# A change to a kernel

A Trainium2 kernel in Tile for eight cores. Each change is traced through the code before it is run; then its result is given, and at the end why.

## The inputs

From the reference program:

~~~python
kernel_name = 'mk_perceiver_d1_seqx_r2_49ff15'
~~~

The reference program's inputs, by name, type and shape, before any split over the cores:

~~~text
x: bfloat16 [1, 512, 512]
ctx_768: bfloat16 [1, 8192, 384]
L0_xattn_Wq: bfloat16 [512, 1024]
L0_xattn_Wk: bfloat16 [384, 1024]
L0_xattn_Wv: bfloat16 [384, 1024]
L0_xattn_Wo: bfloat16 [1024, 512]
L0_xattn_bo: bfloat16 [512]
L0_attn_Wq: bfloat16 [512, 512]
L0_attn_Wk: bfloat16 [512, 512]
L0_attn_Wv: bfloat16 [512, 512]
L0_attn_Wo: bfloat16 [512, 512]
L0_ffn_router_w: bfloat16 [512, 8]
L0_ffn_w_in: bfloat16 [8, 512, 512]
L0_ffn_b_in: bfloat16 [8, 512]
L0_ffn_w_out: bfloat16 [8, 512, 512]
L0_ffn_b_out: bfloat16 [8, 512]
~~~

## The kernel

This version passes the check below. Lines that stand in the diff are not repeated here, as marked.

~~~python
import math
import ml_dtypes
import numpy as np
import concourse.bass as bass
import concourse.tile as tile
from concourse import mybir
BF = mybir.dt.bfloat16
F32 = mybir.dt.float32
ACT = mybir.ActivationFunctionType
ALU = mybir.AluOpType
GROUPS = [list(range(8))]
NC = 8
EPS = 1e-5
BIG = 3.0e38
def input_shard_spec():
    ax = ("core_a", "core_b", "hbm")
    return {
        "x": (None, ax, None),
        "ctx_768": (None, ax, None),
        "L0_attn_Wq": (ax, None),
        "L0_attn_Wk": (ax, None),
        "L0_attn_Wv": (ax, None),
        "L0_attn_Wo": (ax, None),
    }
def _tables():
    bf = ml_dtypes.bfloat16
    cst = np.zeros((128, 272), np.float32)
    cst[:, 0:128] = np.eye(128)
    for r in range(8):
        for xx in range(16):
            cst[16 * r + xx, 128 + xx] = 1.0
    cst[:, 144:272] = 1.0
    inv = (1.0 / 10000.0 ** (np.arange(0, 32, 2, dtype=np.float32) / np.float32(32))).astype(np.float32)
    pos = np.arange(512, dtype=np.float32)
    fr = np.outer(pos, inv).astype(np.float32)
    cos, sin = np.cos(fr), np.sin(fr)
    rope = np.zeros((8, 128, 4, 64), np.float32)
    sc = -1.0 / math.sqrt(32.0)
    for d in range(128):
        j = d % 32
        f = j % 16
        sg = -1.0 if j < 16 else 1.0
        for r in range(8):
            p = slice(64 * r, 64 * r + 64)
            rope[r, d, 0] = cos[p, f]
            rope[r, d, 1] = sg * sin[p, f]
            rope[r, d, 2] = cos[p, f] * sc
            rope[r, d, 3] = sg * sin[p, f] * sc
    mask = np.zeros((8, 128, 4, 8, 16), np.float32)
    t, r, xx = np.meshgrid(np.arange(4), np.arange(8), np.arange(16), indexing="ij")
    tok = 64 * r + 16 * t + xx
    for c in range(8):
        for i in range(128):
            mask[c, i] = np.where(tok > 64 * c + i % 64, BIG, 0.0)
    return cst.astype(bf), rope.reshape(8, 128, 256), mask.reshape(8, 128, 512).astype(bf)
class Kernel:
    def __init__(self, tc, ins, outs):
        self.tc, self.nc, self.ins, self.outs = tc, tc.nc, ins, outs
    def load(self):
        nc, sp, ins = self.nc, self.sp, self.ins
        cst, rope, mask = _tables()
        cst_d = nc.inline_tensor(cst, name="cst_tab")
        rope_d = nc.inline_tensor(rope, name="rope_tab")
# ... lines 64 to 69 stand in the diff
        A.dma_start(out=self.cst[:], in_=cst_d[:, :])
        self.ctx = [sp.tile([128, 4, 384], BF, tag="cx", name=f"ctx{i}", bufs=2) for i in range(2)]
        cv = ins["ctx_768"][0].rearrange("(k p) c -> p k c", p=128)
        wqv = ins["L0_xattn_Wq"][:, :].rearrange("(c p) n -> p c n", p=128)
        wkv = ins["L0_xattn_Wk"][:, :].rearrange("(c p) n -> p c n", p=128)
        wvv = ins["L0_xattn_Wv"][:, :].rearrange("(c p) n -> p c n", p=128)
        self.wq = sp.tile([128, 4, 1024], BF, tag="wq", name="wq")
        self.wk = [sp.tile([128, 3, n], BF, name=f"wk{n}") for n in (256, 768)]
        self.wv = [sp.tile([128, 3, n], BF, name=f"wv{n}") for n in (256, 768)]
        A.dma_start(out=self.wq[:, :, 0:512], in_=wqv[:, :, 0:512])
        S.dma_start(out=self.ctx[0][:], in_=cv[:, 0:4, :])
# ... lines 81 to 92 stand in the diff
        S.dma_start(out=self.rope[:].rearrange("p a b -> p (a b)"), in_=rope_d[bass.ds(pid, 1), :, :].rearrange("o p f -> (o p) f"))
        self.mask = sp.tile([128, 512], BF, name="mask")
        S.dma_start(out=self.mask[:], in_=mask_d[bass.ds(pid, 1), :, :].rearrange("o p f -> (o p) f"))
        self.wrb = sp.tile([128, 4, 8], BF, name="wrb")
        S.dma_start(out=self.wrb[:], in_=ins["L0_ffn_router_w"][:, :].rearrange("(c p) n -> p c n", p=128))
        self.bin = sp.tile([128, 512], BF, name="bin")
        nc.gpsimd.memset(self.bin[:], 0.0)
        S.dma_start(out=self.bin[0:8, :], in_=ins["L0_ffn_b_in"][:, :])
        self.bout = sp.tile([128, 512], BF, name="bout")
        nc.gpsimd.memset(self.bout[:], 0.0)
        S.dma_start(out=self.bout[0:8, :], in_=ins["L0_ffn_b_out"][:, :])
        self.wo = sp.tile([128, 8, 512], BF, name="wo")
        self.win = [sp.tile([128, 4, 512], BF, name=f"win{e}") for e in range(8)]
        self.wout = [sp.tile([128, 4, 512], BF, name=f"wout{e}") for e in range(6)]
        wov = ins["L0_xattn_Wo"][:, :].rearrange("(c p) n -> p c n", p=128)
        self.bulk = [(self.wo[:, 0:4, :], wov[:, 0:4, :]), (self.wo[:, 4:8, :], wov[:, 4:8, :])]
        self.bulk += [(self.win[e][:], ins["L0_ffn_w_in"][e].rearrange("(c p) n -> p c n", p=128)) for e in range(8)]
        self.bulk += [(self.wout[e][:], ins["L0_ffn_w_out"][e].rearrange("(c p) n -> p c n", p=128)) for e in range(6)]
        self.ident = self.cst[:, 0:128]
        self.sel = self.cst[:, 128:144]
        self.mhalf = sp.tile([128, 1], F32, name="mhalf")
        nc.gpsimd.memset(self.mhalf[:], -0.5)
        self.id32 = sp.tile([64, 64], F32, name="id32")
        nc.gpsimd.tensor_copy(self.id32[:], self.cst[0:64, 0:64])
        self.wr = sp.tile([128, 4, 8], F32, name="wr")
        nc.gpsimd.tensor_copy(self.wr[:], self.wrb[:])
    def late_weights(self):
        w = self.sp.tile([128, 2, 4, 512], BF, tag="wq", name="wout67")
        for e in (6, 7):
            self.wout.append(w[:, e - 6])
            self.bulk.append((w[:, e - 6], self.ins["L0_ffn_w_out"][e].rearrange("(c p) n -> p c n", p=128)))
    def load_bulk(self, behind):
        if not self.bulk:
            return
        dst, src = self.bulk.pop(0)
        d = self.nc.sync.dma_start(out=dst, in_=src)
        self.after(d, behind)
    def after(self, late, early):
        self.tc.add_manual_dep(late.ins, early.ins.name, mybir.DependencyInfo(mybir.DependencyClass.Sync, mybir.DependencyReason.DATA), reason="paced load")
    def wcol(self, w, c, j):
        return w[0][:, c, 128 * j : 128 * j + 128] if j < 2 else w[1][:, c, 128 * j - 256 : 128 * j - 128]
# ... lines 134 to 158 stand in the diff
        xt = sp.tile([128, 4, 64], BF, name=f"xt{tag}")
        nc.vector.tensor_copy(xt[:].rearrange("p c t -> p (c t)"), ps[:, 0:256])
        if not fp32:
            return xt
        x32 = sp.tile([128, 4, 64], F32, name=f"x32{tag}")
        nc.scalar.copy(x32[:].rearrange("p c t -> p (c t)"), ps[:, 0:256])
# ... lines 165 to 203 stand in the diff
        ps = self.kvbank(BF)
        for g in range(2):
            for c in range(4):
                o = (4 * g + c) * 128
                nc.tensor.transpose(ps[:, o : o + 128], self.aw[:, g, 128 * c : 128 * c + 128], self.ident)
        nc.vector.tensor_copy(wt[:, 0].rearrange("p c o -> p (c o)"), ps[:, 0:512])
        nc.vector.tensor_copy(wt[:, 1].rearrange("p c o -> p (c o)"), ps[:, 512:1024])
        dv = self.wt[:].rearrange("p g c w (r o) -> p g (c w) r o", r=8)
        sv = wt[:].rearrange("p g c (w o) -> p g (c w) o", w=2)
# ... lines 213 to 224 stand in the diff
        for c in range(3):
            nc.tensor.matmul(ps[:], lhsT=self.wcol(self.wk, c, j), rhs=self.ctxT[i][:, c, :], start=c == 0, stop=c == 2)
        self.KT[j, i] = self.sp.tile([128, 512], BF, tag=f"KT{i}", name=f"KT{i}", bufs=2)
        nc.vector.tensor_copy(self.KT[j, i][:], ps[:])
    def proj_v(self, j, i, ps=None):
        nc = self.nc
        ps = self.kvbank() if ps is None else ps
        for k in range(4):
            for c in range(3):
                nc.tensor.matmul(ps[:, 128 * k : 128 * k + 128], lhsT=self.ctxT[i][:, c, 128 * k : 128 * k + 128], rhs=self.wcol(self.wv, c, j), start=c == 0, stop=c == 2)
        self.V[j, i] = self.sp.tile([128, 4, 2, 65], BF, tag=f"V{i}", name=f"V{i}", bufs=2)
        nc.gpsimd.memset(self.V[j, i][:, :, :, 64:65], 1.0)
        nc.vector.tensor_copy(self.V[j, i][:, :, :, 0:64], ps[:].rearrange("p (k a d) -> p k a d", k=4, a=2))
    def alloc_kv(self):
        sp = self.sp
        self.KT, self.V = {}, {}
        self.recv = [sp.tile([128, 4, 256], BF, name=f"recv{j}") for j in range(8)]
        self.wt = sp.tile([128, 2, 4, 2, 512], BF, tag="wt", name="wtall")
        self.wrot = sp.tile([128, 4, 2, 512], BF, name="wrot")
        self.OT = [sp.tile([128, 64], BF, name=f"OT{j}") for j in range(8)]
    def qk(self, u):
        nc = self.nc
        j, hq, kp = u // 8, (u // 4) % 2, u % 4
        s = self.sbank()
        for i in range(2):
            k = 2 * kp + i
            for a in range(2):
                p = slice(64 * a, 64 * a + 64)
                q = self.qall[j // 4][p, :, 64 * (j % 4) + 32 * hq : 64 * (j % 4) + 32 * hq + 32].rearrange("p r (t x) -> p t r x", t=2)
                nc.tensor.matmul(s[:, a, 256 * i : 256 * i + 256], lhsT=self.KT[j, k // 4][p, 128 * (k % 4) : 128 * (k % 4) + 128], rhs=q, start=True, stop=True)
        P = self.sp.tile([128, 2, 512], BF, tag="P", name="P", bufs=4)
        self.exps[u] = nc.scalar.activation(out=P[:], in_=s[:], func=ACT.Exp, scale=0.125)
        self.P[u] = P
    def pv(self, u, cc):
        nc = self.nc
        j, hq, kp = u // 8, (u // 4) % 2, u % 4
        if kp == 0:
            self.O = self.obank()
        P, O = self.P.pop(u), self.O
        for i in range(2):
            k = 2 * kp + i
            for a in range(2):
                for t in range(2):
                    o = 65 * (2 * t + a)
                    nc.tensor.matmul(O[:, o : o + 65], lhsT=P[:, a, 256 * i + 128 * t : 256 * i + 128 * t + 128], rhs=self.V[j, k // 4][:, k % 4, a, :], start=(k == 0 and a == 0 and t == 0), stop=(k == 7), skip_group_check=True)
        if kp == 3:
            if hq == 0:
                self.osb = self.sp.tile([128, 4, 4, 64], BF, tag="osb", name="osb", bufs=2)
            osb = self.osb
            ov = O[:, 0:260].rearrange("p (t a f) -> p t a f", t=2, a=2)
            nc.vector.tensor_copy(osb[:, 2 * hq : 2 * hq + 2, 0:2, :], ov[:, :, :, 0:64])
            nc.vector.tensor_copy(osb[:, 2 * hq : 2 * hq + 2, 2:4, :], ov[:, :, :, 64:65].to_broadcast([128, 2, 2, 64]))
            if hq == 1:
                inc = cc.remote_dma_broadcast_einops(self.recv[j][:], osb[:].rearrange("p t a f -> p t (a f)"), remote_sem=cc.sems[j], rearrange="R (S p) t f -> S (R p) t f")
                cc.wait_inc(cc.sems[j], inc, acquire=[self.recv[j][:]])
    def combine(self, j):
        nc = self.nc
        ps = self.kvbank()
        r = self.recv[j]
        for g in (1, 0):
            for t in range(4):
                nc.tensor.matmul(ps[:, 64 * g + 16 * t : 64 * g + 16 * t + 16], lhsT=r[:, t, 128 * g : 128 * g + 128], rhs=self.sel, start=True, stop=True)
        rinv = self.sp.tile([128, 64], F32, tag="rinv", name="rinv", bufs=2)
        if True:
            cb = self.sp.tile([128, 128], F32, tag="comb", name="comb", bufs=2)
            nc.vector.tensor_copy(cb[:], ps[:, 0:128])
            nc.vector.reciprocal(rinv[:], cb[:, 64:128])
            nc.vector.tensor_tensor(self.OT[j][:], cb[:, 0:64], rinv[:], op=ALU.mult)
# ... lines 293 to 350 stand in the diff
        self.wo_mm(7)
        self.x1 = self.sp.tile([64, 512], F32, tag="x1", name="x1")
        nc.scalar.copy(self.x1[:], self.wops[0:64, :])
# ... lines 354 to 409 stand in the diff
        def pv(n):
            a, b = n // 2, n % 2
            v = vall[:].rearrange("p t (b u a d) -> p t b u a d", b=2, u=2, a=4)
            for t in range(4):
                nc.tensor.matmul(O[:, 64 * n : 64 * n + 64], lhsT=PT[n][:, 128 * t : 128 * t + 128], rhs=v[:, t, b, :, a, :], start=t == 0, stop=t == 3)
        def norm(lo, hi):
            nc.vector.reciprocal(R[:, 2 * lo : 2 * hi], L[:, 2 * lo : 2 * hi])
            ov = O[:].rearrange("p (a b f) -> p b a f", a=4, b=2)
            rv = R[:].rearrange("p (a b) -> p b a", b=2)
            for u in range(2):
                p = slice(64 * u, 64 * u + 64)
# ... lines 421 to 468 stand in the diff
        nc.vector.max(out=top[:], in_=lg[0:64, 0:8])
        nm = sp.tile([64, 1], F32, name="nm")
        nc.vector.tensor_scalar(nm[:], top[:, 0:1], -1.0, None, ALU.mult)
        ex = sp.tile([64, 8], F32, name="ex")
        es = sp.tile([64, 1], F32, name="es")
        nc.scalar.activation(out=ex[:], in_=lg[0:64, 0:8], func=ACT.Exp, bias=nm[:], accum_out=es[:])
        mk = sp.tile([64, 8], F32, name="mk")
        nc.vector.scalar_tensor_tensor(out=mk[:], in0=lg[0:64, 0:8], scalar=top[:, 1:2], in1=ex[:], op0=ALU.is_ge, op1=ALU.mult)
        er = sp.tile([64, 1], F32, name="er")
# ... lines 478 to 508 stand in the diff
                    for u in range(2):
                        e = 2 * b + u
                        for d in range(4):
# ... lines 512 to 520 stand in the diff
    def expert_in(self, b, xt, H):
        nc = self.nc
        for u in range(2):
            e = 2 * b + u
            for d in range(4):
                o = H[:, 256 * u + 64 * d : 256 * u + 64 * d + 64]
                nc.tensor.matmul(o, lhsT=self.bin[:, 128 * d : 128 * d + 128], rhs=self.ident[:, e : e + 1].to_broadcast([128, 64]), start=True, stop=False)
                for c in range(4):
                    nc.tensor.matmul(o, lhsT=self.win[e][:, c, 128 * d : 128 * d + 128], rhs=xt[:, c, :], start=False, stop=c == 3)
    def expert_act(self, b, H, Gs):
        nc, sp = self.nc, self.sp
        hg = sp.tile([128, 2, 4, 64], BF, tag="hg", name="hg", bufs=2)
        nc.scalar.activation(out=hg[:].rearrange("p e d i -> p (e d i)"), in_=H, func=ACT.Gelu_apprx_tanh)
        hh = sp.tile([128, 2, 4, 64], BF, tag="P", name="hh", bufs=4)
        for u in range(2):
            nc.vector.tensor_tensor(hh[:, u], hg[:, u], Gs[:, 2 * b + u, :].unsqueeze(1).to_broadcast([128, 4, 64]), op=ALU.mult)
# ... lines 537 to 553 stand in the diff
                self.moe()
def kernel(tc: tile.TileContext, ins: dict, outs: list) -> None:
    Kernel(tc, ins, outs).run()
~~~

## The check

Each version is built for the chip and then run in the instruction-level simulator with its race detector on. The run must end, and the outputs must be finite and agree with the reference within bounds. A version can fail by a data race, a semaphore race, a deadlock, NaN or inf, wrong values, a read of memory that it has not written, or a refusal by the build. The simulator fills memory that was never written with NaN and refuses most reads of bytes that still belong to an earlier tile. Tile gives a tile its slot at its first write; tiles of one tag take their slots in the order in which the code first writes them, while other ready work may be reordered; a deadlock over slots is found when the kernel is built.

## Change 1, to the kernel above

~~~diff
--- before.py
+++ after.py
@@ -64,6 +64,8 @@
         mask_d = nc.inline_tensor(mask, name="mask_tab")
         S, A = nc.sync, nc.scalar
         pid = nc.sync.partition_id()
+        self.junk = sp.tile([128, 512], BF, tag="vs", name="junk")
+        nc.vector.memset(self.junk[:], 0.0)
         self.x0 = sp.tile([64, 512], BF, name="x0")
         S.dma_start(out=self.x0[:], in_=ins["x"][0])
         self.cst = sp.tile([128, 272], BF, name="cst")
@@ -81,12 +83,12 @@
         A.dma_start(out=self.wk[0][:], in_=wkv[:, :, 0:256])
         S.dma_start(out=self.ctx[1][:], in_=cv[:, 4:8, :])
         A.dma_start(out=self.wv[0][:], in_=wvv[:, :, 0:256])
-        S.dma_start(out=self.wq[:, :, 512:1024], in_=wqv[:, :, 512:1024])
         S.dma_start(out=self.wk[1][:], in_=wkv[:, :, 256:1024])
         S.dma_start(out=self.wv[1][:], in_=wvv[:, :, 256:1024])
         self.aw = sp.tile([128, 2, 512], BF, name="aw")
         for k, n in enumerate(("Wq", "Wk", "Wv", "Wo")):
             S.dma_start(out=self.aw[64 * (k % 2) : 64 * (k % 2) + 64, k // 2, :], in_=ins[f"L0_attn_{n}"][:, :])
+        S.dma_start(out=self.wq[:, :, 512:1024], in_=wqv[:, :, 512:1024])
         self.bo = sp.tile([64, 512], BF, name="bo")
         S.dma_start(out=self.bo[:], in_=ins["L0_xattn_bo"][:].unsqueeze(0).to_broadcast([64, 512]))
         self.rope = sp.tile([128, 4, 64], F32, name="rope")
@@ -134,25 +136,30 @@
     def kvbank(self, dt=F32):
         return self.pp.tile([128, 512 if dt is F32 else 1024], dt, tag="kv", name="kvb", bufs=1)
     def sbank(self):
-        return self.pp.tile([128, 2, 512], F32, tag="s", name="sb", bufs=3)
+        return self.ps.tile([128, 2, 512], F32, tag="s", name="sb", bufs=3)
     def obank(self):
         return self.pp.tile([128, 512], F32, tag="o", name="ob", bufs=1)
-    def layernorm(self, src, tag, fp32=False, bank=None, fill=0):
+    def bank(self):
+        return self.ps.tile([128, 512], F32, tag="b", name="bk", bufs=6)
+    def warm(self, n, d):
+        for _ in range(n):
+            self.nc.tensor.matmul(d, lhsT=self.junk[:, 0:128], rhs=self.junk[:], start=True, stop=True)
+    def layernorm(self, src, tag, fp32=False, sb=None, fill=0):
         nc, sp = self.nc, self.sp
         st = sp.tile([64, 6], F32, name=f"st{tag}")
         nc.vector.bn_stats(out=st[:], in_=src)
         mv = sp.tile([64, 2], F32, name=f"mv{tag}")
         nc.vector.bn_aggr(out=mv[:], in_=st[:])
-        rs = sp.tile([64, 1], F32, name=f"rs{tag}")
         ve = sp.tile([64, 1], F32, name=f"ve{tag}")
         nc.vector.tensor_scalar(ve[:], mv[:, 1:2], EPS, None, ALU.add)
+        rs = sp.tile([64, 1], F32, name=f"rs{tag}")
         nc.gpsimd.tensor_tensor(rs[:], ve[:], self.mhalf[0:64, :], op=ALU.pow)
         dt = F32 if fp32 else BF
         xn = sp.tile([64, 512], dt, tag="xf" if fp32 else "xn", name=f"xn{tag}")
-        nc.vector.tensor_scalar(xn[:], src, mv[:, 0:1], rs[:], ALU.subtract, ALU.mult)
+        nc.vector.tensor_scalar(xn[:], src if sb is None else sb, mv[:, 0:1], rs[:], ALU.subtract, ALU.mult)
         if fill:
-            self.warm(fill)
-        ps = self.kvbank(dt)
+            self.warm(fill, self.obank()[:])
+        ps = self.obank()[:] if fp32 else self.obank()[:].bitcast(BF)
         ident = self.id32[:] if fp32 else self.ident[0:64, 0:64]
         for c in range(4):
             nc.tensor.transpose(ps[:, 64 * c : 64 * c + 64], xn[:, 128 * c : 128 * c + 128], ident)
@@ -165,39 +172,29 @@
         return xt, x32
     def front(self):
         nc, sp = self.nc, self.sp
-        xt = self.layernorm(self.x0[:], "a")
-        self.qall = []
-        ps = self.sbank()
-        for h in range(2):
-            for d in range(4):
-                for c in range(4):
-                    nc.tensor.matmul(ps[:, h, 64 * d : 64 * d + 64], lhsT=self.wq[:, c, 512 * h + 128 * d : 512 * h + 128 * d + 128], rhs=xt[:, c, :], start=c == 0, stop=c == 3)
-            qm = sp.tile([128, 256], BF, name=f"qm{h}")
-            nc.vector.tensor_copy(qm[:], ps[:, h, 0:256])
-            qa = sp.tile([128, 8, 256], BF, name=f"qall{h}")
-            self.allgather(qa[:], qm[:])
-            self.qall.append(qa)
-    def ctx_transpose(self):
+        self.qm = [sp.tile([128, 256], BF, name=f"qm{h}") for h in range(2)]
+        self.qall = [sp.tile([128, 8, 256], BF, tag=f"qall{h}", name=f"qall{h}") for h in range(2)]
+        self.xta = self.layernorm(self.x0[:], "a", fill=10)
+    def proj_q(self, h, cc):
+        nc = self.nc
+        ps = self.kvbank()
+        for d in range(4):
+            for c in range(4):
+                nc.tensor.matmul(ps[:, 64 * d : 64 * d + 64], lhsT=self.wq[:, c, 512 * h + 128 * d : 512 * h + 128 * d + 128], rhs=self.xta[:, c, :], start=c == 0, stop=c == 3)
+        nc.vector.tensor_copy(self.qm[h][:], ps[:, 0:256])
+        inc = cc.remote_dma_broadcast_einops(self.qall[h][:], self.qm[h][:], remote_sem=cc.sems[10 + h], repeat="R p f -> S p R f")
+        cc.wait_inc(cc.sems[10 + h], inc, acquire=[self.qall[h][:]])
+    def ctx_transpose(self, i):
         nc, sp = self.nc, self.sp
-        self.ctxT = [sp.tile([128, 3, 512], BF, name=f"ctxT{i}") for i in range(2)]
-        for i in range(2):
+        self.ctxT[i] = sp.tile([128, 3, 512], BF, name=f"ctxT{i}")
+        for c in range(3):
             ps = self.sbank()[:].rearrange("p a n -> p (a n)").bitcast(BF)
-            for c in range(3):
-                for k in range(4):
-                    o = 512 * c + 128 * k
-                    nc.tensor.transpose(ps[:, o : o + 128], self.ctx[i][:, k, 128 * c : 128 * c + 128], self.ident)
-                if c % 2 == 0:
-                    nc.vector.tensor_copy(self.ctxT[i][:, c, :], ps[:, 512 * c : 512 * c + 512])
-                else:
-                    nc.scalar.copy(self.ctxT[i][:, c, :], ps[:, 512 * c : 512 * c + 512])
-    def exchange(self, dst, src, **kw):
-        tc = self.tc
-        with tc.collective(replica_groups=GROUPS, shared_outs=[dst], sems=1) as cc:
-            (recv,) = cc.sems
-            inc = cc.remote_dma_broadcast_einops(dst, src, remote_sem=recv, **kw)
-            cc.wait_inc(recv, inc, acquire=[dst])
-    def allgather(self, dst, src):
-        self.exchange(dst, src, repeat="R p f -> S p R f")
+            for k in range(4):
+                nc.tensor.transpose(ps[:, 128 * k : 128 * k + 128], self.ctx[i][:, k, 128 * c : 128 * c + 128], self.ident)
+            if c % 2 == 0:
+                nc.vector.tensor_copy(self.ctxT[i][:, c, :], ps[:, 0:512])
+            else:
+                nc.scalar.copy(self.ctxT[i][:, c, :], ps[:, 0:512])
     def weights_exchange(self, cc):
         nc, sp = self.nc, self.sp
         wt = sp.tile([128, 2, 4, 128], BF, name="wtl")
@@ -213,12 +210,10 @@
         for h in range(2):
             inc = cc.remote_dma_broadcast_einops(dv[:, h], sv[:, h], remote_sem=cc.sems[8 + h], repeat="R p m o -> S p m R o")
             cc.wait_inc(cc.sems[8 + h], inc, acquire=[self.wt[:, h]])
-    def rotated_weights(self):
-        for c in range(4):
-            sv = self.wt[:, 0, c].rearrange("p w (h u j) -> p (w h) u j", u=2, j=16)
-            dv = self.wrot[:, c].rearrange("p w (h u j) -> p (w h) u j", u=2, j=16)
-            for u in range(2):
-                self.nc.gpsimd.tensor_copy(dv[:, :, u, :], sv[:, :, 1 - u, :])
+    def rotated_weights(self, c, u):
+        sv = self.wt[:, 0, c].rearrange("p w (h u j) -> p (w h) u j", u=2, j=16)
+        dv = self.wrot[:, c].rearrange("p w (h u j) -> p (w h) u j", u=2, j=16)
+        self.nc.vector.tensor_copy(dv[:, :, u, :], sv[:, :, 1 - u, :])
     def proj_k(self, j, i, ps=None):
         nc = self.nc
         ps = self.kvbank() if ps is None else ps
@@ -293,58 +288,59 @@
     def cross(self):
         nc, tc = self.nc, self.tc
         self.exps, self.P = {}, {}
-        for f in (self.proj_k, self.proj_v):
-            b = self.sbank()
+        self.ctxT = [None, None]
+        shared = [r[:] for r in self.recv] + [self.wt[:]] + [q[:] for q in self.qall]
+        with tc.collective(replica_groups=GROUPS, shared_outs=shared, sems=12) as cc:
+            self.proj_q(0, cc)
             for i in range(2):
-                f(0, i, b[:, i, :])
-        with tc.collective(replica_groups=GROUPS, shared_outs=[r[:] for r in self.recv] + [self.wt[:]], sems=10) as cc:
-            with tc.manual_schedule(engines={mybir.EngineType.PE}):
-                self.qk(0)
-                for s in range(32):
-                    j, r = s // 4, s % 4
-                    for u in (2 * s + 1, 2 * s + 2):
-                        if u < 64:
-                            self.qk(u)
-                    if r == 0 and j > 1:
-                        self.combine(j - 2)
-                    if s == 30:
-                        self.combine(6)
-                    if s > 0:
-                        self.pv(2 * s - 1, cc)
-                    if j < 7:
-                        (self.proj_k if r < 2 else self.proj_v)(j + 1, r % 2)
-                    elif s == 31:
-                        self.wops = self.kvbank()
-                        self.residual()
-                        for m in range(7):
-                            self.wo_mm(m)
-                    self.pv(2 * s, cc)
-                    if s == 1:
-                        self.weights_exchange(cc)
-                    if s == 16:
-                        self.rotated_weights()
-                    if s >= 6:
-                        self.load_bulk(self.exps[2 * s])
-                self.pv(63, cc)
+                self.ctx_transpose(i)
+                self.proj_k(0, i)
+            self.qk(0)
+            for s in range(32):
+                j, r = s // 4, s % 4
+                for u in (2 * s + 1, 2 * s + 2):
+                    if u < 64:
+                        self.qk(u)
+                if s == 0:
+                    self.proj_v(0, 0)
+                    self.proj_v(0, 1)
+                if r == 0 and j > 1:
+                    self.combine(j - 2)
+                if s == 30:
+                    self.combine(6)
+                if s > 0:
+                    self.pv(2 * s - 1, cc)
+                if j < 7:
+                    (self.proj_k if r < 2 else self.proj_v)(j + 1, r % 2)
+                self.pv(2 * s, cc)
+                if s == 1:
+                    self.weights_exchange(cc)
+                if s == 4:
+                    self.proj_q(1, cc)
+                    self.late_weights()
+                if 17 <= s < 25:
+                    self.rotated_weights((s - 17) // 2, (s - 17) % 2)
+                if s >= 6:
+                    self.load_bulk(self.exps[2 * s])
+            self.pv(63, cc)
+            self.wops = self.kvbank()
+            self.residual()
+            for m in range(7):
+                self.wo_mm(m)
     def residual(self):
         for b in (self.x0, self.bo):
             self.nc.tensor.matmul(self.wops[0:64, :], lhsT=self.ident[0:64, 0:64], rhs=b[:], start=b is self.x0, stop=False)
     def wo_mm(self, m):
         self.nc.tensor.matmul(self.wops[0:64, :], lhsT=self.OT[m][:], rhs=self.wo[:, m, :], start=False, stop=m == 7)
-    def warm(self, n):
-        if n:
-            d = self.sbank()
-            for _ in range(n):
-                self.nc.tensor.matmul(d[:, 0, :], lhsT=self.wo[:, 0, 0:128], rhs=self.wo[:, 1, :], start=True, stop=True)
     def combine7(self):
         nc = self.nc
-        self.warm(6)
+        self.warm(2, self.bank()[:])
         ps = self.obank()
         r = self.recv[7]
         for g in (1, 0):
             for t in range(4):
                 nc.tensor.matmul(ps[:, 64 * g + 16 * t : 64 * g + 16 * t + 16], lhsT=r[:, t, 128 * g : 128 * g + 128], rhs=self.sel, start=True, stop=True)
-        self.warm(2)
+        self.warm(3, self.bank()[:])
         rinv = self.sp.tile([128, 64], F32, tag="rinv", name="rinv", bufs=2)
         nc.vector.reciprocal(rinv[:], ps[:, 64:128])
         nc.vector.tensor_tensor(self.OT[7][:], ps[:, 0:64], rinv[:], op=ALU.mult)
@@ -354,56 +350,59 @@
     def self_attn(self, cc):
         nc, sp, tc = self.nc, self.sp, self.tc
         kall, vall = self.kall, self.vall
-        xt = self.layernorm(self.wops[0:64, :], "b", fill=7)
+        xt = self.layernorm(self.wops[0:64, :], "b", sb=self.x1[:], fill=9)
         wt, wr = self.wt, self.wrot
-        qk = sp.tile([128, 2, 4, 64], BF, name="qk")
+        qk = [sp.tile([128, 4, 64], BF, name=f"qk{u}") for u in range(2)]
         def proj(u):
-            s = self.sbank()
-            t = sp.tile([128, 2, 4, 64], F32, tag="rt", name="rt")
+            ts = []
             for g, w in ((0, wt[:, 0]), (1, wr)):
+                s = self.bank()
+                t = sp.tile([128, 4, 64], F32, tag=f"rt{g}", name=f"rt{g}")
                 for d in range(4):
                     for c in range(4):
-                        nc.tensor.matmul(s[:, g, 64 * d : 64 * d + 64], lhsT=w[:, c, u, 128 * d : 128 * d + 128], rhs=xt[:, c, :], start=c == 0, stop=c == 3)
+                        nc.tensor.matmul(s[:, 64 * d : 64 * d + 64], lhsT=w[:, c, u, 128 * d : 128 * d + 128], rhs=xt[:, c, :], start=c == 0, stop=c == 3)
                 tab = self.rope[:, (2 if u == 0 else 0) + g, :].unsqueeze(1).to_broadcast([128, 4, 64])
-                nc.vector.tensor_tensor(t[:, g], s[:, g, 0:256].rearrange("p (c i) -> p c i", c=4), tab, op=ALU.mult)
-            nc.vector.tensor_tensor(qk[:, u], t[:, 0], t[:, 1], op=ALU.add)
+                nc.vector.tensor_tensor(t[:], s[:, 0:256].rearrange("p (c i) -> p c i", c=4), tab, op=ALU.mult)
+                ts.append(t)
+            nc.vector.tensor_tensor(qk[u][:], ts[0][:], ts[1][:], op=ALU.add)
         proj(1)
-        inc = cc.remote_dma_broadcast_einops(kall[:], qk[:, 1].rearrange("p c i -> p (c i)"), remote_sem=cc.sems[0], repeat="R p f -> S p R f")
-        ps = self.obank()
+        inc = cc.remote_dma_broadcast_einops(kall[:], qk[1][:].rearrange("p c i -> p (c i)"), remote_sem=cc.sems[0], repeat="R p f -> S p R f")
+        proj(0)
+        ps = self.bank()
         for c in range(4):
             nc.tensor.matmul(ps[0:64, :], lhsT=xt[:, c, :], rhs=wt[:, 1, c, 0, :], start=c == 0, stop=c == 3)
-        vs = sp.tile([64, 512], BF, name="vs")
+        vs = sp.tile([64, 512], BF, tag="vs", name="vs")
         nc.scalar.copy(vs[:], ps[0:64, :])
         inc2 = cc.remote_dma_broadcast_einops(vall[:], vs[:], remote_sem=cc.sems[1], repeat="R (t x) f -> S (R x) t f", sizes={"t": 4})
-        proj(0)
         cc.wait_inc(cc.sems[0], inc, acquire=[kall[:]])
         cc.wait_inc(cc.sems[1], inc2, acquire=[vall[:]])
-        self.warm(3)
+        x2p = self.x2p = self.kvbank()
+        self.warm(3, x2p[:])
         O = self.obank()
         L = sp.tile([128, 8], F32, name="L")
         R = sp.tile([128, 8], F32, name="R")
         on = sp.tile([128, 2, 4, 32], BF, name="on")
         S, PT, PP = {}, {}, {}
         def score(a):
-            S[a] = s = self.sbank()
             p = slice(32 * a, 32 * a + 32)
             for b in range(2):
+                s = S[2 * a + b] = self.bank()
                 for u in range(2):
                     c = 2 * b + u
                     kk = kall[p, :, 64 * c : 64 * c + 64].rearrange("p r (t x) -> p t r x", t=4)
-                    nc.tensor.matmul(s[64 * u : 64 * u + 64, b, :], lhsT=qk[p, 0, c, :], rhs=kk, start=True, stop=True)
+                    nc.tensor.matmul(s[64 * u : 64 * u + 64, :], lhsT=qk[0][p, c, :], rhs=kk, start=True, stop=True)
         def soft(n):
-            s = S[n // 2][:, n % 2, :]
+            s = S[n][:]
             m = sp.tile([128, 1], F32, tag="am", name="am", bufs=4)
             nc.vector.tensor_tensor_reduce(out=s, in0=s, in1=self.mask[:], scale=1.0, scalar=BIG, op0=ALU.add, op1=ALU.min, accum_out=m[:])
             PP[n] = sp.tile([128, 512], BF, tag="P", name="AP", bufs=4)
             nc.scalar.activation(out=PP[n][:], in_=s, func=ACT.Exp, scale=-1.0, bias=m[:], accum_out=L[:, n : n + 1])
         def trans(n):
-            pt = S[n // 2][:, n % 2, :].bitcast(BF)
+            pt = S[n][:].bitcast(BF)
             for t in range(4):
                 nc.tensor.transpose(pt[:, 128 * t : 128 * t + 128], PP[n][:, 128 * t : 128 * t + 128], self.ident)
             PT[n] = sp.tile([128, 512], BF, tag="APT", name="APT", bufs=4)
-            if n in (6, 4):
+            if n in (4, 6):
                 nc.scalar.copy(PT[n][:], pt[:, 0:512])
             else:
                 nc.vector.tensor_copy(PT[n][:], pt[:, 0:512])
@@ -421,48 +420,51 @@
                 nc.vector.tensor_tensor(on[p, :, lo:hi, :], ov[p, :, lo:hi, 32 * u : 32 * u + 32], rv[p, :, lo:hi].unsqueeze(3).to_broadcast([64, 2, hi - lo, 32]), op=ALU.mult)
         for a in range(3):
             score(a)
-        for n in range(3):
+        for n in range(4):
             soft(n)
         trans(0)
-        soft(3)
+        self.warm(1, x2p[:])
         trans(1)
+        soft(4)
         score(3)
-        soft(4)
         trans(2)
         pv(0)
         soft(5)
+        self.warm(1, x2p[:])
         trans(3)
         pv(1)
         soft(6)
+        self.warm(1, x2p[:])
         trans(4)
         pv(2)
         soft(7)
+        self.warm(1, x2p[:])
         trans(5)
         pv(3)
+        nc.tensor.matmul(x2p[0:64, :], lhsT=self.id32[:], rhs=self.x1[:], start=True, stop=False)
+        trans(6)
         pv(4)
-        trans(6)
         pv(5)
-        norm(0, 3)
-        self.warm(2)
         trans(7)
         pv(6)
         pv(7)
-        norm(3, 4)
-        self.x2p = self.kvbank()
-        nc.tensor.matmul(self.x2p[0:64, :], lhsT=self.id32[:], rhs=self.x1[:], start=True, stop=False)
-        pt = self.sbank()[:].rearrange("p a n -> p (a n)").bitcast(BF)
+        norm(0, 4)
+        pt = self.bank()[:].bitcast(BF)
         for b in range(2):
             nc.tensor.transpose(pt[:, 128 * b : 128 * b + 128], on[:, b].rearrange("p a d -> p (a d)"), self.ident)
         onT = sp.tile([128, 4, 64], BF, name="onT")
         nc.vector.tensor_copy(onT[:].rearrange("p c i -> p (c i)"), pt[:, 0:256])
+        self.warm(1, self.bank()[:])
         for c in range(4):
-            nc.tensor.matmul(self.x2p[0:64, :], lhsT=onT[:, c, :], rhs=wt[:, 1, c, 1, :], start=False, stop=c == 3)
+            nc.tensor.matmul(x2p[0:64, :], lhsT=onT[:, c, :], rhs=wt[:, 1, c, 1, :], start=False, stop=c == 3)
         self.x2 = sp.tile([64, 512], F32, tag="xb", name="x2")
-        nc.scalar.copy(self.x2[:], self.x2p[0:64, :])
+        nc.scalar.copy(self.x2[:], x2p[0:64, :])
     def moe(self):
         nc, sp, tc = self.nc, self.sp, self.tc
-        xt, x32 = self.layernorm(self.x2p[0:64, :], "c", fp32=True, fill=7)
+        xt, x32 = self.layernorm(self.x2p[0:64, :], "c", fp32=True, sb=self.x2[:], fill=9)
         lg = self.kvbank()
+        H = [self.bank() for b in range(4)]
+        self.expert_in(0, xt, H[0][:])
         for c in range(4):
             nc.tensor.matmul(lg[0:64, 0:8], lhsT=x32[:, c, :], rhs=self.wr[:, c, :], start=c == 0, stop=c == 3)
         top = sp.tile([64, 8], F32, name="top")
@@ -478,31 +480,26 @@
         nc.vector.reciprocal(er[:], es[:])
         gate = sp.tile([64, 8], BF, name="gate")
         nc.vector.tensor_scalar(gate[:], mk[:], er[:], None, ALU.mult)
-        hs = [self.sbank() for _ in range(2)]
-        H = [hs[b // 2][:, b % 2, :] for b in range(4)]
-        self.expert_in(0, xt, H[0])
-        self.expert_in(1, xt, H[1])
-        self.expert_in(2, xt, H[2])
+        self.expert_in(1, xt, H[1][:])
+        self.expert_in(2, xt, H[2][:])
         G = self.obank()
         for e in range(8):
             nc.tensor.matmul(G[:, 64 * e : 64 * e + 64], lhsT=gate[:, e : e + 1].to_broadcast([64, 128]), rhs=self.ident[0:64, 0:64], start=True, stop=True)
-        gt = self.sbank()
-        nc.tensor.matmul(gt[0:8, 0, 0:64], lhsT=gate[:], rhs=self.ident[0:64, 0:64], start=True, stop=True)
+        gt = self.bank()
+        nc.tensor.matmul(gt[0:8, 0:64], lhsT=gate[:], rhs=self.ident[0:64, 0:64], start=True, stop=True)
         Gs = sp.tile([128, 8, 64], BF, name="Gs")
         nc.vector.tensor_copy(Gs[:].rearrange("p e i -> p (e i)"), G[:])
         gts = sp.tile([128, 64], BF, name="gts")
         nc.gpsimd.memset(gts[:], 0.0)
-        nc.vector.tensor_copy(gts[0:8, :], gt[0:8, 0, 0:64])
-        self.expert_in(3, xt, H[3])
-        hgs = [self.expert_act(b, H[b], Gs) for b in range(4)]
+        nc.vector.tensor_copy(gts[0:8, :], gt[0:8, 0:64])
+        self.expert_in(3, xt, H[3][:])
+        hgs = [self.expert_act(b, H[b][:], Gs) for b in range(4)]
         Y = [self.kvbank(), self.obank()]
         zs = [slice(256 * z, 256 * z + 256) for z in range(2)]
         for z in range(2):
-            nc.tensor.matmul(Y[z][0:64, 0:256], lhsT=self.id32[:], rhs=self.x2[:, zs[z]], start=True, stop=False, skip_group_check=True)
-        for z in range(2):
-            nc.tensor.matmul(Y[z][0:64, 0:256], lhsT=gts[:], rhs=self.bout[:, zs[z]], start=False, stop=False, skip_group_check=True)
+            nc.tensor.matmul(Y[z][0:64, 0:256], lhsT=gts[:], rhs=self.bout[:, zs[z]], start=True, stop=False, skip_group_check=True)
         oall = self.oall
-        ob = sp.tile([64, 2, 256], BF, name="ob")
+        ob = [sp.tile([64, 256], BF, name=f"ob{z}") for z in range(2)]
         with tc.collective(replica_groups=GROUPS, shared_outs=[o[:] for o in oall], sems=2) as cc:
             for z in range(2):
                 for b in range(4):
@@ -512,9 +509,9 @@
                             h = d % 2
                             nc.tensor.matmul(Y[z][64 * h : 64 * h + 64, 0:256], lhsT=hgs[b][:, u, d, :], rhs=self.wout[e][:, d, zs[z]], start=(h == 1 and e == 0 and d == 1), stop=(e == 7 and d >= 2), skip_group_check=True)
                 yh = sp.tile([64, 256], F32, tag="yh", name="yh", bufs=2)
-                nc.scalar.copy(yh[:], Y[z][64:128, 0:256])
-                nc.vector.tensor_tensor(ob[:, z], Y[z][0:64, 0:256], yh[:], op=ALU.add)
-                inc = cc.remote_dma_broadcast_einops(oall[z][:], ob[:, z], remote_sem=cc.sems[z], repeat="R p f -> S p R f")
+                nc.vector.tensor_tensor(yh[:], Y[z][64:128, 0:256], self.x2[:, zs[z]], op=ALU.add)
+                nc.vector.tensor_tensor(ob[z][:], Y[z][0:64, 0:256], yh[:], op=ALU.add)
+                inc = cc.remote_dma_broadcast_einops(oall[z][:], ob[z][:], remote_sem=cc.sems[z], repeat="R p f -> S p R f")
                 cc.wait_inc(cc.sems[z], inc, acquire=[oall[z][:]])
                 eng = nc.sync if z == 0 else nc.scalar
                 eng.dma_start(out=self.outs[0][0].rearrange("(r p) f -> p r f", r=8)[:, :, zs[z]], in_=oall[z][:])
@@ -537,17 +534,16 @@
         return hh
     def run(self):
         tc = self.tc
-        with tc.sbuf_pool(name="sb", bufs=1) as self.sp, tc.psum_pool(name="ps", bufs=1) as self.pp:
+        with tc.sbuf_pool(name="sb", bufs=1) as self.sp, tc.psum_pool(name="ps", bufs=1) as self.pp, tc.manual_schedule(engines={mybir.EngineType.PE}):
             self.load()
             self.alloc_kv()
-            self.front()
-            self.ctx_transpose()
-            self.late_weights()
-            self.cross()
-            self.kall = self.sp.tile([128, 8, 256], BF, tag="cx", name="kall", bufs=2)
-            self.vall = self.sp.tile([128, 4, 512], BF, tag="cx", name="vall", bufs=2)
-            self.oall = [self.sp.tile([64, 8, 256], BF, tag=f"qall{z}", name=f"oall{z}") for z in range(2)]
-            with tc.manual_schedule(engines={mybir.EngineType.PE}):
+            with tc.psum_pool(name="ps2", bufs=1) as self.ps:
+                self.front()
+                self.cross()
+            with tc.psum_pool(name="ps3", bufs=1) as self.ps:
+                self.kall = self.sp.tile([128, 8, 256], BF, tag="cx", name="kall", bufs=2)
+                self.vall = self.sp.tile([128, 4, 512], BF, tag="cx", name="vall", bufs=2)
+                self.oall = [self.sp.tile([64, 8, 256], BF, tag=f"qall{z}", name=f"oall{z}") for z in range(2)]
                 with tc.collective(replica_groups=GROUPS, shared_outs=[self.kall[:], self.vall[:]], sems=2) as cc:
                     self.combine7()
                     self.self_attn(cc)
~~~

### Trace

1. The diff, hunk by hunk.
 - load: new `self.junk`, [128, 512] BF, tag "vs", pool `sp`, memset on Vector; the load of the second half of `wq` moves behind the `aw` loads.
 - Banks: `sbank` moves to `self.ps`, new `bank()` has tag "b", 6 bufs; `warm(n, d)` reads `junk`.
 - `layernorm`: normalises from `sb`, transposes into `obank`.
 - front, `proj_q`, `ctx_transpose`: query exchanges become sems 10 and 11 of the cross collective; `qall` gets tags qall0 and qall1.
 - `rotated_weights`: eight Vector copies instead of one GpSimd burst.
 - cross: new order, `sems=12`, `late_weights` at s = 4.
 - `combine7`, `self_attn`: one-bank tiles, warm matmuls into `x2p`, `vs` gets tag "vs", split `qk` and `rt`.
 - moe: `H` in single banks, residual added on Vector, `ob` split.
 - run: PE in manual schedule throughout; PSUM pools ps2, then ps3.

2. PSUM totals. Pool `pp` holds "kv" (1 bank) and "o" (1 bank). ps2 holds "s", 3 tiles of 2 banks, or 6. ps3 holds "b", 6. Each phase has 2 + 6 = 8 banks of 2 KiB, exactly what a partition has. This fits.

3. Does everything read before the cross phase have a writer? `junk` is written by `nc.vector.memset(self.junk[:], 0.0)` before `fill=10` reads it. `wq[:, :, 512:1024]` is loaded before `proj_q(1, cc)` at s = 4. `self.ctxT = [None, None]` is filled by `ctx_transpose(i)` before each `proj_k(0, i)`. `proj_v(0, 0)` and `(0, 1)` come at s = 0, before `pv(0)`. `qall[1]` is read from u = 32, issued as 2s+2 at s = 15, well after s = 4. No hole appears.

4. Semaphores of the cross collective: `sems[j]` for j = 0..7, `8 + h` for the weights, `10 + h` for the queries. The indices 0..11 are distinct and `sems=12` covers them. Each is waited once with its own `inc`. This closes.

5. The "wq" slot: `late_weights` creates `wout67` at s = 4 after `proj_q(1, cc)`, the last reader of `wq`. Its DMAs are entries 17 and 18 of `self.bulk`, popped at s = 22 and 23. The matmuls of `proj_q(1)` precede these in PE order, so that slot turns over.

6. The "vs" slot. Pool `sp` has `bufs=1`, and neither tile gives its own count, so `junk` and `vs = sp.tile([64, 512], BF, tag="vs", name="vs")` share one slot. The first occupant is `junk`, through the memset. The second takes the slot at its first write, `nc.scalar.copy(vs[:], ps[0:64, :])` in `self_attn`. Is the last reader of `junk` ahead of that copy? The readers are all `warm` calls, through `lhsT=self.junk[:, 0:128], rhs=self.junk[:]`. Before the copy stand the fill of 10, the 2 and 3 of `combine7`, and the fill of 9 in layernorm "b". After it stand `self.warm(3, x2p[:])`, four `self.warm(1, x2p[:])` between the scores, `self.warm(1, self.bank()[:])` after `onT`, and `fill=9` in layernorm "c". The last reader is therefore in `moe`, long after the copy.

7. Can those later readers run before the copy? A tile's release depends on all its accessors, so the copy into `vs` waits for every one of these warm matmuls. PE is under `tc.manual_schedule(engines={mybir.EngineType.PE})` for all of `run`, so its instructions stay in written order.
 - `warm(3, x2p[:])` could run, since it needs only `junk` and the kv bank.
 - The warm matmul after `soft(5)` follows `pv(0)` on PE. `pv(0)` reads `v = vall[:]`.
 - `vall` is filled by `remote_dma_broadcast_einops(vall[:], vs[:], ...)`, whose source is `vs`.

 The chain is: copy into `vs`, needs release of `junk`, needs the warm matmul after `soft(5)`, behind `pv(0)`, needs `vall`, needs the broadcast of `vs`, needs the copy. That is a cycle. Even without PE order it closes through data: the fill in layernorm "c" writes an `obank` tile that must follow the `O` tile in its single slot, and `O` is written by `pv` from `vall`.

8. Could the slot be handed over early, so that a late warm would read the data of `vs` instead? The release is tied to all accessors and not to the `tile()` call, so the handover does not come early. The different partition counts, 128 and 64, do not help, since a tag's slots are sized to the largest tile and there is one of them.

9. The "b" tag. Scores a = 0..2 take six banks, S[0]..S[5]. `score(3)` needs two more, after `trans(0)` and `trans(1)` and their copies into `PT`; both transposes precede `score(3)` on PE and the copies need only those. The final `pt` needs one of the earlier banks, whose copy is already issued. No slot cycle here.

10. The "P" tag, 4 bufs: `soft(0)` to `soft(3)` take four, `soft(4)` follows `trans(0)` and `trans(1)`, and `soft(5)` to `soft(7)` need the slots of PP[1] to PP[3], read by `trans(1)` to `trans(3)`, each issued earlier. Closed.

11. `x2p` accumulation. Each warm uses `start=True, stop=True`; then the `x1` matmul has `start=True, stop=False` and the four `onT` matmuls follow without start. No warm touches `x2p` between these, so the sum is intact. The Trainium skill's PSUM page says such a first matmul clears the written bits of the bank in its quadrants and overwrites, so the zeros left by the warms do not matter.

12. moe. `Y[z][0:64]` starts with the `gts` matmul; partitions 64 to 127 start at `h == 1 and e == 0 and d == 1`. These are different quadrants, so the second start does not clear the first group's bits. `yh` takes one PSUM and one SBUF operand, so the Vector limit of one PSUM tensor input holds. `x2` is added once, in `yh`, replacing the removed identity matmul.

13. Weighing. The only fault found is the single "vs" slot: `junk` must outlive the first write of `vs`, yet `vs` needs its slot. It does not depend on timing, because PE order and data dependences both close the loop. Being a deadlock over slots, it should be reported while the kernel is built, before any value is computed. The forecast is a deadlock.

Verdict before the run: it deadlocks (chance of passing: 4 in 100).

### Result

The version deadlocked.

~~~text
concourse.bass_interp.DeadlockException: Deadlock detected!
Tile vs_1979 (needed by I-1980, InstTensorCopy from kernel.py::375) is waiting for a slot of tag 'vs' (without tag= or offset=, a tile's tag is its name) of pool 'sb' (bufs=1); all of that tag's slots are held by junk_104.
If the tiles on a line above must be live at the same time, raise bufs= for their tag or give some of them another tag.
Core 0, ins I-1981, InstRemoteDMABroadcastHostgenTriggerAnt from kernel.py::376 deadlocked waiting for instruction I-1980, InstTensorCopy from kernel.py::375 to complete in instruction I-1981
Core 0, ins I-1982, InstRemoteWaitInc from kernel.py::377 deadlocked waiting for instruction I-1981, InstRemoteDMABroadcastHostgenTriggerAnt from kernel.py::376 to start in instruction I-1982
Core 0, ins I-1983, InstRemoteWaitInc from kernel.py::378 deadlocked waiting for instruction I-1981, InstRemoteDMABroadcastHostgenTriggerAnt from kernel.py::376 to complete in instruction I-1983
Core 0, ins I-1983, InstRemoteWaitInc from kernel.py::378 deadlocked waiting for instruction I-1982, InstRemoteWaitInc from kernel.py::377 to start in instruction I-1983
Core 0, ins I-1993, InstMatmult from kernel.py::393 deadlocked waiting for instruction I-1982, InstRemoteWaitInc from kernel.py::377 to complete in instruction I-1993
Core 0, ins I-1994, InstMatmult from kernel.py::393 deadlocked waiting for instruction I-1982, InstRemoteWaitInc from kernel.py::377 to complete in instruction I-1994
Core 0, ins I-1994, InstMatmult from kernel.py::393 deadlocked waiting for instruction I-1993, InstMatmult from kernel.py::393 to start in instruction I-1994
Core 0, ins I-1996, InstMatmult from kernel.py::393 deadlocked waiting for instruction I-1993, InstMatmult from kernel.py::393 to start in instruction I-1996
Core 0, ins I-1996, InstMatmult fr
~~~

## Trying a fix

Steps 6 and 7 found this: `vs_1979`, needed by copy I-1980, waits for the one 'vs' slot held by `junk_104`. `vs` needs another slot; tag "xn" has a dead [64, 512] BF tile there and costs no space, while `junk` stays live.

~~~diff
--- before.py
+++ after.py
@@ -372,5 +372,5 @@
         for c in range(4):
             nc.tensor.matmul(ps[0:64, :], lhsT=xt[:, c, :], rhs=wt[:, 1, c, 0, :], start=c == 0, stop=c == 3)
-        vs = sp.tile([64, 512], BF, tag="vs", name="vs")
+        vs = sp.tile([64, 512], BF, tag="xn", name="vs")
         nc.scalar.copy(vs[:], ps[0:64, :])
         inc2 = cc.remote_dma_broadcast_einops(vall[:], vs[:], remote_sem=cc.sems[1], repeat="R (t x) f -> S (R x) t f", sizes={"t": 4})
~~~

The "xn" occupant of layernorm "b" is last read by four transposes, which precede the value matmuls whose result fills `vs`. Layernorm "c" uses "xf", so nothing takes the slot after the broadcast. The copy no longer waits for warm matmuls, and SBUF does not grow. PSUM slots traced as closed. The remaining risk is a race or value fault in the large change that the build deadlock hid. Chance of passing: 86 in 100.

The patched version passed the check.

The run confirms that moving `vs` off the slot of `junk` ends the deadlock, and that no further fault stops the simulator; the patched version was not run on a chip. It cures the fault and gives up nothing: the transposes that read the "xn" tile already precede the matmuls that feed `vs`. A tag of its own for `junk` would also end the ring, for 1,024 bytes more per partition. The change's hunks were not tested singly.

## Why change 1 failed

Tile's stated rules decide the case: a tile gets its slot at its first write, and a release depends on all accessors. A tile with readers that wait for the next tile's first write therefore cannot share a single slot with it. Before the change `vs` had a slot to itself under its own name, and the warm matmuls read `self.wo`, which shares no slot with it.

On a chip. The build stops while the instructions are being ordered, so no program exists and nothing reaches a chip.

The trace in hindsight. Steps 6 and 7 decided it: the list of warms after the copy, and the chain back to the copy. The ring in step 7 through `pv(0)` and `vall` is real; the message shows a stop already sooner, at I-1993, which waits for I-1982. By the diff's line numbers, `kernel.py::393` is the matmul in `score`, which reads `kall`. The trace's way round without PE order, through the single "o" slot, also holds.

One phrase in step 5 is false: "precede these in PE order". "These" are the loads of `wout67`, issued by `self.nc.sync.dma_start`, so PE order does not place them. The release of the `wq` slot does. Step 6's "between the scores" is loose as well: only the first of the four single `x2p` warms stands before `score(3)`, and the other three come after it.

The patched version settles the doubts over the "wq", "b" and "P" slots and the twelve semaphores in the simulator. Step 13 names no second fault, and the run showed none.

To carry over. When two tiles share a tag that has one slot, list every access to the earlier tile that the code places after the later tile's first write. If any of them depends, through data or engine order, on that first write, the slot can never change hands.
